# A change to a kernel

A Trainium2 kernel in Tile for eight cores. Each change is traced through the code before it is run; then its result is given, and at the end why.

## The inputs

From the reference program:

~~~python
kernel_name = 'mk_metaformer_d1_conv_nchw128_1a4910'
~~~

The reference program's inputs, by name, type and shape, before any split over the cores:

~~~text
x: bfloat16 [2, 128, 256, 256]
L0_conv_W_qkv: bfloat16 [384, 128]
L0_conv_W_out: bfloat16 [128, 128]
L0_conv_rel_height: bfloat16 [23, 32]
L0_conv_rel_width: bfloat16 [23, 32]
L0_ffn_router_w: bfloat16 [128, 8]
L0_ffn_router_b: bfloat16 [8]
L0_ffn_expert_w: bfloat16 [8, 128, 128]
L0_ffn_expert_b: bfloat16 [8, 128]
~~~

## The kernel

This version passes the check below. Parts that the changes do not touch are left out, as marked.

~~~python
import itertools
import numpy as np
import concourse.bass as bass
from concourse import mybir
from concourse.libnrt import PhysicalAddress, get_dma_mask_from_physical
from concourse.replica_groups import logical_to_physical_core_id
F32 = mybir.dt.float32
F16 = mybir.dt.float16
BF = mybir.dt.bfloat16
A = mybir.AluOpType
AF = mybir.ActivationFunctionType
AX = mybir.AxisListType.X
SCALE = 32 ** -0.5
NCH = 8
PEG = (7,)
NEG = -30000.0
LOCAL = False
X1B = 4
MODEL = False
DUTY = 5000
SL = 0.05
IDLE = {}
KEYS = (-0.2, 1.0, 0.0, 1.0, -1.0, 1.6, 1.0)
def input_shard_spec():
    return {}
def _consts():
    ident = np.eye(128, dtype=np.float32)
    e = np.zeros((128, 64), np.float32)
    mb = np.zeros((128, 2), np.float32)
    for h in range(4):
# ... lines 31 to 34 left out
        for u in range(2):
            for bb in range(10):
                if not 4 * u <= bb < 4 * u + 6:
                    mb[32 * h + 6 + bb, u] = NEG
    tie = np.tile(-1e-6 * np.arange(8, dtype=np.float32), (128, 1))
    return np.concatenate([ident, e, mb, tie], axis=1)
def _halo():
    t = np.ones((8, 128, 2), np.float32)
    t[0::4, :, 0] = 0.0
    t[3::4, :, 1] = 0.0
    return t.reshape(8 * 128, 2)
def kernel(tc, ins, outs):
    nc = tc.nc
    PE, V, S, G = nc.tensor, nc.vector, nc.scalar, nc.gpsimd
    x, out = ins["x"], outs[0]
    pid = nc.partition_id()
    sp_pid = nc.sync.partition_id()
    qd = pid % 4
    xb = (pid // 4) * 128
    row0 = qd * 64
    xf = x[:, :, :, :].rearrange("b c h w -> (b c) h w")
    with (
        tc.sbuf_pool(name="const", bufs=1) as cp,
        tc.sbuf_pool(name="big", bufs=1) as big,
        tc.sbuf_pool(name="work", bufs=2) as wk,
        tc.psum_pool(name="ps", bufs=1) as pp,
    ):
        banks = []
        def PG(dt, shape):
            return pp.tile(shape, dt, tag=banks.pop(0), name="g", bufs=1)
        def P2(dt=F32, shape=None):
            return pp.tile(shape, dt, tag=f"b{7 - next(rot) % 2}", name="g", bufs=1)
        rot = itertools.count()
        xin = big.tile([128, 68, 256], BF, name="xin")
        def band_rows(b):
            return (0, 12) if b == 0 else (8 * b + 4, 8 * b + 12)
        def load(eng, pa, n, src):
            eng.dma_start(
                out=xin[:, pa : pa + n, :], in_=xf[bass.ds(xb, 128), bass.ds(src, n), :]
            )
# ... lines 75 to 78 left out
        cst = cp.tile([128, 202], F32, name="cst")
        nc.scalar.dma_start(out=cst[:], in_=cst_d[:, :])
        halo_d = nc.inline_tensor(_halo())
        halo = cp.tile([128, 2], F32, name="halo")
        nc.sync.dma_start(out=halo[:], in_=halo_d[bass.ds(pid * 128, 128), :])
        wraw = cp.tile([128, 3, 128], BF, name="wraw")
# ... lines 85 to 87 left out
        relraw = cp.tile([18, 32], BF, name="relraw")
        nc.scalar.dma_start(out=relraw[0:9, :], in_=ins["L0_conv_rel_height"][5:22:2, :])
        nc.scalar.dma_start(out=relraw[9:18, :], in_=ins["L0_conv_rel_width"][5:22:2, :])
        woraw = cp.tile([128, 128], BF, name="woraw")
        nc.scalar.dma_start(out=woraw[:], in_=ins["L0_conv_W_out"][:, :])
        rwraw = cp.tile([128, 8], BF, name="rwraw")
        nc.scalar.dma_start(out=rwraw[:], in_=ins["L0_ffn_router_w"][:, :])
        rbraw = cp.tile([128, 8], BF, name="rbraw")
# ... lines 96 to 98 left out
        ewraw = cp.tile([128, 8, 128], BF, name="ewraw")
# ... lines 100 to 102 left out
        wl = cp.tile([128, 4, 8, 4, 32], F16, name="wl")
        G.memset(wl[:], 0.0)
        ebsel = cp.tile([128, 16, 128], BF, name="ebsel")
        G.memset(ebsel[:], 0.0)
        for b in range(1, NCH):
            pa, pb = band_rows(b)
            if b < NCH - 1:
                load(nc.sync, pa, 8, row0 + pa - 2)
            else:
                load(nc.sync, pa, 6, row0 + pa - 2)
                load(nc.sync, 66, 2, 64 * ((qd + 1) % 4))
        for t in range(16):
            nc.sync.dma_start(
                out=ebsel[8 * t : 8 * t + 8, t, :], in_=ins["L0_ffn_expert_b"][:, :]
            )
        id16 = cp.tile([128, 128], F16, name="id16")
        idb = cp.tile([128, 128], BF, name="idb")
        e16 = cp.tile([128, 64], F16, name="e16")
        inv = cp.tile([128, 128], BF, name="inv")
        V.memset(inv[:], 1.0 / 128.0)
        ones = cp.tile([128, 32], BF, name="ones")
        V.memset(ones[:], 1.0)
        eps1 = cp.tile([128, 2], F32, name="eps1")
        V.memset(eps1[:, 0:1], 1e-6)
        V.memset(eps1[:, 1:2], 1e-5)
        V.tensor_copy(id16[:], cst[:, 0:128])
        mbias = cst[:, 192:194]
        wsum = cp.tile([128, 3], F32, name="wsum")
        wc = cp.tile([128, 3, 128], F16, name="wc")
        wt = cp.tile([128, 3, 128], F16, name="wt")
        wot = cp.tile([128, 128], F16, name="wot")
        rb = cp.tile([128, 8], F32, name="rb")
        rel4 = cp.tile([18, 4, 32], F16, name="rel4")
        relbd = cp.tile([128, 4, 18], F16, name="relbd")
        V.memset(relbd[:], 0.0)
        wlb = cp.tile([128, 4, 18], F16, name="wlb")
        rwx = cp.tile([128, 9], F16, name="rwx")
        ewc = cp.tile([128, 8, 128], F16, name="ewc")
        def setup_qkv():
            V.tensor_reduce(wsum[:], wraw[:], axis=AX, op=A.add)
            V.tensor_scalar_mul(wsum[:], wsum[:], -1.0 / 128.0)
            for j in range(3):
                V.tensor_scalar(
                    wc[:, j, :], wraw[:, j, :], wsum[:, j : j + 1], SCALE if j == 0 else 1.0,
                    op0=A.add, op1=A.mult,
                )
            pt = P2(F16, [128, 3, 128])
            for j in range(3):
                PE.transpose(out=pt[:, j, :], in_=wc[:, j, :], identity=id16[:])
            S.copy(wt[:], pt[:])
        def setup_rel():
            for h in range(4):
                V.tensor_copy(rel4[:, h, :], relraw[:])
            pt3 = P2(F16, [128, 18])
            PE.transpose(
                out=pt3[:], in_=rel4[:].rearrange("r h d -> r (h d)"), identity=id16[0:18, 0:18]
            )
            for h in range(4):
                V.tensor_copy(relbd[32 * h : 32 * h + 32, h, :], pt3[32 * h : 32 * h + 32, :])
            pt4 = P2(F32, [128, 4, 18])
            PE.matmul(pt4[:], lhsT=wc[:, 0, :], rhs=relbd[:], start=True, stop=True)
            V.tensor_copy(wlb[:], pt4[:])
            for i in range(4):
                V.tensor_copy(
                    wl[:, i, :, :, 0:6],
                    wlb[:, :, 3 - i : 9 - i].unsqueeze(1).broadcast_to([128, 8, 4, 6]),
                )
            for jj in range(8):
                u, j = jj // 4, jj % 4
                cp_op = S.copy if jj % 2 else V.tensor_copy
                cp_op(
                    wl[:, :, jj, :, 6 + 4 * u : 12 + 4 * u],
                    wlb[:, :, 12 - j : 18 - j].unsqueeze(1).broadcast_to([128, 4, 4, 6]),
                )
            V.tensor_copy(e16[:], cst[:, 128:192])
        def setup_out():
            V.tensor_copy(idb[:], cst[:, 0:128])
            V.tensor_tensor(rb[:], rbraw[:], cst[:, 194:202], op=A.add)
            pt2 = P2(BF, [128, 128])
            PE.transpose(out=pt2[:], in_=woraw[:], identity=idb[:])
            S.copy(wot[:], pt2[:])
            pt5 = P2(F32, [128, 8])
            PE.matmul(pt5[:], lhsT=inv[:], rhs=rwraw[:], start=True, stop=True)
            V.tensor_tensor(rwx[:, 0:8], rwraw[:], pt5[:], op=A.subtract)
            V.memset(rwx[:, 8:9], 1.0 / 128.0)
            for hf in range(2):
                pt6 = P2(F32, [128, 4, 128])
                es = slice(4 * hf, 4 * hf + 4)
                PE.matmul(pt6[:], lhsT=inv[:], rhs=ewraw[:, es, :], start=True, stop=True)
                V.tensor_tensor(ewc[:, es, :], ewraw[:, es, :], pt6[:], op=A.subtract)
        def rstd(var, n, eps_col, dst):
            lnv = wk.tile([128, 24], F32, name="lnv", bufs=3)
            S.activation(lnv[:, 0:n], var, AF.Ln, bias=eps1[:, eps_col : eps_col + 1])
            S.activation(dst, lnv[:, 0:n], AF.Exp, scale=-0.5)
        st8 = [dict() for _ in range(NCH)]
        def step(f, pe=0.0, needs=(), posts=(), gives=(), tag=None, hold=None, use=None, cols=0):
            return dict(f=f, pe=pe, needs=needs, posts=posts, gives=gives, tag=tag, hold=hold, use=use, cols=cols)
        def prep(c):
            d = st8[c]
            pa, pb = band_rows(c)
            nr = pb - pa
            nt = 2 * nr
            o0 = pa - 8 * c
            steps = []
            def f0():
                d["xsq"] = wk.tile([128, 12, 256], BF, name="xsq", bufs=1)
                if c == 0:
                    for r0 in range(2, 12, 2):
                        if r0 in (4, 10):
                            S.activation(d["xsq"][:, r0 : r0 + 2, :], xin[:, r0 : r0 + 2, :], AF.Square)
                        else:
                            xr = xin[:, r0 : r0 + 2, :]
                            V.tensor_tensor(d["xsq"][:, r0 : r0 + 2, :], xr, xr, op=A.mult)
                    V.tensor_tensor(d["xsq"][:, 0:2, :], xin[:, 0:2, :], xin[:, 0:2, :], op=A.mult)
                else:
                    G.tensor_tensor(d["xsq"][:, 0:nr, :], xin[:, pa:pb, :], xin[:, pa:pb, :], op=A.mult)
                d["xh"] = xh = wk.tile([128, 12, 260], F16, name="xh", bufs=2)
                V.memset(xh[:, :, 0:2], 0.0)
                V.memset(xh[:, :, 258:260], 0.0)
                if c:
                    V.tensor_copy(xh[:, 0:4, 2:258], st8[c - 1]["xh"][:, 8:12, 2:258])
            steps.append(step(f0, needs=[("xh", c - 1), ("f1", c - 1), ("fl", c - 2)],
                              posts=[("G", 0.5 * nr) if c else ("V", 1.3)], gives=[("xsq", c)]))
            def f1():
                st = PG(F32, [128, 24, 2])
                for t in range(nt):
                    r, c0 = t // 2, 128 * (t % 2)
                    PE.matmul(st[:, t, 0:1], lhsT=xin[:, pa + r, c0 : c0 + 128], rhs=inv[:, 0:1], start=True, stop=True)
                for t in range(nt):
                    r, c0 = t // 2, 128 * (t % 2)
                    PE.matmul(st[:, t, 1:2], lhsT=d["xsq"][:, r, c0 : c0 + 128], rhs=inv[:, 0:1], start=True, stop=True)
                sts = wk.tile([128, 24, 2], F32, name="sts")
                V.tensor_copy(sts[:, 0:nt, :], st[:, 0:nt, :])
                var = wk.tile([128, 24], F32, name="var")
                V.tensor_tensor(var[:, 0:nt], sts[:, 0:nt, 0], sts[:, 0:nt, 0], op=A.mult)
                V.tensor_tensor(var[:, 0:nt], sts[:, 0:nt, 1], var[:, 0:nt], op=A.subtract)
                V.tensor_scalar_max(var[:, 0:nt], var[:, 0:nt], 0.0)
                d["r16"] = r16 = wk.tile([128, 24], F16, name="r16")
                rstd(var[:, 0:nt], nt, 0, r16[:, 0:nt])
                if c == 0:
                    V.tensor_scalar_mul(r16[:, 0:4], r16[:, 0:4], halo[:, 0:1])
                if c == NCH - 1:
                    V.tensor_scalar_mul(r16[:, nt - 4 : nt], r16[:, nt - 4 : nt], halo[:, 1:2])
            steps.append(step(f1, 0.026 * 2 * nt, [("xsq", c)], [("V", 0.6, 1.1), ("A", 0.2, 0.25), ("A", 0.2, 0.25)],
                              [("r16", c), ("f1", c)], tag="g", cols=50))
            def frb(r0):
                def f():
                    rp = PG(F16, [128, 4, 256])
                    for t in range(8):
                        PE.transpose(
                            out=rp[:, t // 2, 128 * (t % 2) : 128 * (t % 2) + 128],
                            in_=d["r16"][:, 2 * r0 + t : 2 * r0 + t + 1].broadcast_to([128, 128]),
                            identity=id16[:],
                        )
                    V.tensor_tensor(
                        d["xh"][:, o0 + r0 : o0 + r0 + 4, 2:258], rp[:], xin[:, pa + r0 : pa + r0 + 4, :], op=A.mult
                    )
                return f
            if c == 0:
                steps.append(step(setup_qkv, 0.4, posts=[("V", 0.8)]))
            for r0 in range(0, nr, 4):
                steps.append(step(frb(r0), 0.55, [("r16", c)], [("V", 0.6)],
                                  [("xh", c)] if r0 + 4 >= nr else [], tag="g", cols=1024))
            def fxp():
                d["xp"] = xp = wk.tile([128, 2, 2, 132, 6], F16, name="xp")
                d["kk"] = wk.tile([128, 2, 2, 780], F16, name="kk")
                V.memset(xp[:, :, :, 130:132, :], 0.0)
                for pj in range(2):
                    for pi in range(2):
                        cp_op = G.tensor_copy
                        if c == 0 and pi + pj < 2:
                            cp_op = S.copy if pj else V.tensor_copy
                        cp_op(
                            xp[:, pi, pj, 0:130, :],
                            d["xh"][:, pi : pi + 11 : 2, pj:260:2].rearrange("p a c -> p c a"),
                        )
                d["qq"] = wk.tile([128, 8, 256], F16, name="qq")
                d["ll"] = wk.tile([128, 4, 64, 8], F16, name="ll")
            steps.append(step(fxp, needs=[("xh", c), ("fa", c - 2)], posts=[("G", 6.0 if c else 1.7)], gives=[("xp", c)]))
            if c == 0:
                steps.append(step(setup_rel, 0.3, posts=[("V", 0.8)], tag=None))
            def fq(r):
                def f():
                    qp = PG(F32, [128, 2, 256])
                    PE.matmul(qp[:], lhsT=wt[:, 0, :], rhs=d["xh"][:, 2 + r : 4 + r, 2:258], start=True, stop=True)
                    S.copy(d["qq"][:, r : r + 2, :], qp[:])
                return f
            for r in range(0, 8, 2):
                steps.append(step(fq(r), 0.27, [("xh", c), ("fa", c - 2)], [("A", 0.48)], tag="g", cols=512))
            def fl(i):
                def f():
                    xi = d["xh"][:, :, 2:258].rearrange("p r (px w) -> p r w px", w=16)
                    lp = PG(F32, [128, 8, 64])
                    for jj in range(8):
                        PE.matmul(
                            lp[:, jj, :], lhsT=wl[:, i, jj, :, :],
                            rhs=xi[:, 2 + 2 * i : 4 + 2 * i, 2 * jj : 2 * jj + 2, :], start=True, stop=True,
                        )
                    for u in range(2):
                        S.activation(
                            d["ll"][:, i, :, 4 * u : 4 * u + 4].rearrange("p s j -> p j s"),
                            lp[:, 4 * u : 4 * u + 4, :],
                            AF.Identity, bias=mbias[:, u : u + 1],
                        )
                return f
            for i in range(4):
                steps.append(step(fl(i), 0.28, [("xh", c)], [("A", 0.36), ("A", 0.36)],
                                  [("fl", c)] if i == 3 else [], tag="g", cols=512))
            def fk(pi, pj, hf):
                def f():
                    kp = PG(F32, [128, 390])
                    PE.matmul(
                        kp[:], lhsT=wt[:, 1, :],
                        rhs=d["xp"][:, pi, pj, 65 * hf : 65 * hf + 65, :], start=True, stop=True,
                    )
                    S.copy(d["kk"][:, pi, pj, 390 * hf : 390 * hf + 390], kp[:])
                return f
            for pj in range(2):
                for pi in range(2):
                    for hf in range(2):
                        steps.append(step(fk(pi, pj, hf), 0.2, [("xp", c)], [("A", 0.39)],
                                          [("kk", c, pj)] if pi + hf == 2 else [], tag="g", cols=390))
            if c == 0:
                steps.append(step(setup_out, 0.6, posts=[("V", 2.0)], gives=[("set", 0)]))
            return steps
        def attn(c):
            d = st8[c]
            R = 8 * c + 2
            steps = []
            def fv(pj, p0, eng):
                def f():
                    if p0 == 0:
                        d["vv", pj] = wk.tile([128, 16, 128], F16, name="vv", bufs=2)
                        if pj == 0:
                            d["oo"] = wk.tile([128, 8, 256], F16, name="oo", bufs=1)
                    vp = PG(F32, [128, 4, 128])
                    for px in range(4):
                        for pi in range(2):
                            PE.matmul(
                                vp[64 * pi : 64 * pi + 64, px, :],
                                lhsT=d["xp"][:, pi, pj, :, :].rearrange("p c a -> p (c a)")[:, 48 * (p0 + px) : 48 * (p0 + px) + 64],
                                rhs=wt[:, 2, :], start=True, stop=True,
                            )
                    if eng:
                        S.copy(d["vv", pj][:, p0 : p0 + 4, :], vp[:])
                    else:
                        V.tensor_copy(d["vv", pj][:, p0 : p0 + 4, :], vp[:])
                gives = [("vv", c, pj)] if p0 == 12 else []
                need = [("fa", c, pj - 2) if pj > 1 else ("fa", c - 1, pj)] if p0 == 0 else []
                return step(f, 0.36, [("xp", c)] + need, [("A", 0.48) if eng else ("V", 0.6)], gives, tag="g", cols=700)
            def fs(pj, hp, half):
                def f():
                    if half == 0:
                        if hp == 0:
                            d["ee", pj] = wk.tile([128, 4, 512], BF, name="ee", bufs=2)
                        d["s", hp] = s2 = [PG(F32, [128, 512]) for _ in range(2)]
                        for h in (2 * hp, 2 * hp + 1):
                            for pi in range(2):
                                PE.matmul(
                                    s2[h % 2][64 * pi : 64 * pi + 64, :],
                                    lhsT=e16[32 * h : 32 * h + 32, :],
                                    rhs=d["ll"][32 * h : 32 * h + 32, :, 16 * (2 * pi + pj) : 16 * (2 * pi + pj) + 16, :],
                                    start=True, stop=False, skip_group_check=True,
                                )
                    s2 = d["s", hp]
                    for px in range(8 * half, 8 * half + 8):
                        c0 = 16 * px + pj
                        for pi in range(2):
                            for h in (2 * hp, 2 * hp + 1):
                                hs = slice(32 * h, 32 * h + 32)
                                PE.matmul(
                                    s2[h % 2][64 * pi : 64 * pi + 60, :].rearrange("p (i c) -> p i c", i=4)[:, :, 8 * px : 8 * px + 8],
                                    lhsT=d["kk"][hs, pi, pj, 48 * px : 48 * px + 60],
                                    rhs=d["qq"][hs, pi : pi + 7 : 2, c0 : c0 + 15 : 2],
                                    start=False, stop=(px == 15), skip_group_check=True,
                                )
                    if half:
                        for k in range(2):
                            S.activation(d["ee", pj][:, 2 * hp + k, :], s2[k][:], AF.Exp)
                if half == 0:
                    return step(f, 0.65, [("kk", c, pj), ("fl", c), ("fa", c - 1, pj)], tag="s", hold=("s", c, pj, hp), cols=750)
                return step(f, 0.42, cols=250, posts=[("A", 0.49), ("A", 0.49)], gives=[("ee", c, pj, hp)], use=("s", c, pj, hp))
            def fa(pj, pi):
                def f():
                    ee, vv = d["ee", pj], d["vv", pj]
                    ps = slice(64 * pi, 64 * pi + 60)
                    dn = PG(F32, [128, 512])
                    av = PG(F32, [128, 512])
                    for h in range(4):
                        PE.matmul(dn[32 * h : 32 * h + 32, :], lhsT=ones[ps, :], rhs=ee[ps, h, :], start=True, stop=True)
                    for px in range(16):
                        for h in range(4):
                            PE.matmul(
                                av[32 * h : 32 * h + 32, :].rearrange("p (i c) -> p i c", i=4)[:, :, 8 * px : 8 * px + 8],
                                lhsT=vv[ps, px, 32 * h : 32 * h + 32],
                                rhs=ee[ps, h, :].rearrange("p (i c) -> p i c", i=4)[:, :, 8 * px : 8 * px + 8],
                                start=True, stop=True, skip_group_check=True,
                            )
                    ld = wk.tile([128, 512], F32, name="ld")
                    S.activation(ld[:], dn[:], AF.Ln)
                    S.activation(ld[:], ld[:], AF.Exp, scale=-1.0)
                    ov = d["oo"][:].rearrange("p (i a) (c b) -> p a i c b", a=2, b=2)
                    V.tensor_tensor(
                        ov[:, pi, :, :, pj],
                        av[:].rearrange("p (i c) -> p i c", i=4),
                        ld[:].rearrange("p (i c) -> p i c", i=4), op=A.mult,
                    )
                need = [("ee", c, pj, 0), ("ee", c, pj, 1), ("vv", c, pj), ("x1", c - 1)]
                g = [("fa", c, pj)] if pi else []
                if pi and pj:
                    g.append(("fa", c))
                return step(f, 0.75, need, [("A", 0.57), ("A", 0.57), ("V", 0.6)], g, tag="gg", cols=1900)
            def fy(r):
                def f():
                    if r == 0:
                        d["x1"] = wk.tile([128, 8, 256], F16, name="x1", bufs=X1B)
                    yp = PG(F32, [128, 2, 256])
                    PE.matmul(yp[:], lhsT=idb[:], rhs=xin[:, R + r : R + r + 2, :], start=True, stop=False)
                    PE.matmul(yp[:], lhsT=wot[:], rhs=d["oo"][:, r : r + 2, :], start=False, stop=True)
                    S.copy(d["x1"][:, r : r + 2, :], yp[:])
                return step(f, 0.53, [("fa", c), ("mm", c - X1B), ("set", 0)], [("A", 0.48)], [("x1", c)] if r == 6 else [], tag="g", cols=1024)
            for pj in range(2):
# ... lines 425 to 437 left out
        def moe1(c):
            d = st8[c]
            def f0():
                x1f = d["x1"][:].rearrange("p r w -> p (r w)")
                d["xq"] = wk.tile([128, 2048], BF, name="xq", bufs=1)
                if c < NCH - 1:
                    G.tensor_tensor(d["xq"][:], x1f, x1f, op=A.mult)
                else:
                    for k in range(4):
                        px = slice(512 * k, 512 * k + 512)
                        if k % 2:
                            S.activation(d["xq"][:, px], x1f[:, px], AF.Square)
                        else:
                            V.tensor_tensor(d["xq"][:, px], x1f[:, px], x1f[:, px], op=A.mult)
            def f1():
# ... lines 453 to 460 left out
                sg = wk.tile([128, 16, 10], F32, name="sg")
                V.tensor_copy(sg[:], sp[:])
                var = wk.tile([128, 16], F32, name="var2")
# ... lines 464 to 466 left out
                r2 = wk.tile([128, 16], F32, name="r2")
                rstd(var[:], 16, 1, r2[:])
                def b8(t):
                    return t[:].unsqueeze(2).broadcast_to([128, 16, 8])
                lg = wk.tile([128, 16, 8], F32, name="lg")
                V.tensor_tensor(lg[:], sg[:, :, 0:8], b8(r2), op=A.mult)
                V.tensor_tensor(lg[:], lg[:], rb[:].unsqueeze(1).broadcast_to([128, 16, 8]), op=A.add)
                m1 = wk.tile([128, 16], F32, name="m1")
                V.tensor_reduce(m1[:], lg[:], axis=AX, op=A.max)
                V.tensor_tensor(lg[:], lg[:], b8(m1), op=A.subtract)
                pe = wk.tile([128, 16, 8], F32, name="pe")
                S.activation(pe[:], lg[:], AF.Exp)
                l2 = wk.tile([128, 16, 8], F32, name="l2")
# ... lines 480 to 486 left out
                d["gg"] = gg = wk.tile([128, 2, 16, 8], F16, name="gg")
                V.tensor_tensor(gg[:, 0], pe[:], b8(m1), op=A.mult)
                V.tensor_tensor(gg[:, 1], gg[:, 0], b8(r2), op=A.mult)
            def fg():
                gtp = PG(F16, [128, 2, 128])
                for k in range(2):
                    PE.transpose(
                        out=gtp[:, k, :], in_=d["gg"][:, k].rearrange("p t e -> p (t e)"), identity=id16[:]
                    )
                d["gt"] = gt = wk.tile([128, 2, 128], F16, name="gt")
                V.tensor_copy(gt[:], gtp[:])
                if c in PEG:
                    return
                d["gd"] = gd = tc.dram_tile([8, 16, 128], F16, name=f"gd{c}")
                nc.sync.dma_start(out=gd[:, :, :].rearrange("e t i -> t e i"), in_=gt[:, 1, :])
# ... lines 502 to 507 left out
        NGB = 6
        def moe2(c):
            d = st8[c]
            steps = []
            def fgb(u):
                def f():
                    if u == 0:
                        d["ot"] = wk.tile([128, 2048], BF, name="ot", bufs=2)
                    d["gb", u] = gb = wk.tile([128, 8, 256], F16, name="gb", bufs=NGB)
                    nc.sync.dma_start(
                        out=gb[:],
                        in_=d["gd"][:, 2 * u : 2 * u + 2, :].rearrange("e t i -> e (t i)").partition_broadcast(128),
                    )
                prev = ("mm", c, u - NGB) if u >= NGB else ("mm", c - 1, u + 8 - NGB)
                return step(f, 0.0, [("gd", c), prev], [("D", 1.5)], [("gb", c, u)])
            def fxg(u):
                def f():
                    x1v = d["x1"][:].rearrange("p r w -> p (r w)")[:, 256 * u : 256 * u + 256]
                    V.tensor_tensor(
                        d["gb", u][:], d["gb", u][:], x1v.unsqueeze(1).broadcast_to([128, 8, 256]), op=A.mult
                    )
                return step(f, 0.0, [("gb", c, u)], [("V", 1.2)], [("xg", c, u)])
            def fgp(u):
                def f():
                    if u == 0:
                        d["ot"] = wk.tile([128, 2048], BF, name="ot", bufs=2)
                    d["gb", u] = xg = wk.tile([128, 8, 256], F16, name="gb", bufs=NGB)
                    gp = [PG(F16, [128, 8, 2, 64]) for _ in range(2)]
                    for e in range(8):
                        for t in range(2):
                            for rg in range(2):
                                rs = slice(64 * rg, 64 * rg + 64)
                                PE.transpose(
                                    out=gp[rg][:, e, t, :],
                                    in_=d["gg"][rs, 1, 2 * u + t, e : e + 1].broadcast_to([64, 128]),
                                    identity=id16[rs, rs],
                                )
                    x1v = d["x1"][:].rearrange("p r w -> p (r w)")[:, 256 * u : 256 * u + 256].rearrange(
                        "p (t i) -> p t i", t=2)
                    for rg in range(2):
                        rs = slice(64 * rg, 64 * rg + 64)
                        V.tensor_tensor(
                            xg[:].rearrange("p e (t i) -> p e t i", t=2)[:, :, :, rs], gp[rg][:],
                            x1v[:, :, rs].unsqueeze(1).broadcast_to([128, 8, 2, 64]), op=A.mult,
                        )
# ... lines 553 to 555 left out
                def f():
                    if u % 2 == 0:
                        d["y"] = PG(F32, [128, 512])
                    w = 256 * (u % 2)
                    yu = d["y"][:, w : w + 256]
                    for t in range(2):
                        PE.matmul(
                            yu[:, 128 * t : 128 * t + 128], lhsT=ebsel[:, 2 * u + t, :], rhs=d["gt"][:, 0, :],
                            start=True, stop=False, skip_group_check=True,
                        )
                    for e in range(8):
                        PE.matmul(
                            yu, lhsT=ewc[:, e, :], rhs=d["gb", u][:, e, :],
                            start=False, stop=(e == 7), skip_group_check=True,
                        )
                    if u % 2:
                        px = slice(256 * (u - 1), 256 * (u + 1))
                        V.tensor_tensor(
                            d["ot"][:, px], d["y"][:], d["x1"][:].rearrange("p r w -> p (r w)")[:, px], op=A.add
                        )
# ... lines 576 to 598 left out
        evs = [nc.dram_tensor(f"ev{c}_{p0}", [7, 128, n], BF) for c, p0, n in pieces]
        def send(c, p0, n):
            ot = st8[c]["ot"]
            if LOCAL:
# ... lines 603 to 605 left out
                )
                return
            k = pieces.index((c, p0, n))
            for arm in tc.SwitchCoreId([mybir.EngineType.Pool], n=128):
                rank = arm.logical % 8
                chip = arm.logical - rank
# ... lines 612 to 623 left out
        def write(c, p0, n, r, m):
            if LOCAL:
                return
            k = pieces.index((c, p0, n))
            a = 2048 * c + p0
            q = r % 4
            dst = out[r // 4, :, :, :].rearrange("c (q r) w -> c q (r w)", q=4)[:, q : q + m, a : a + n]
            if r:
                src = evs[k][r - 1 : r - 1 + m, :, :].rearrange("q p f -> p q f")
            else:
                src = st8[c]["ot"][:, p0 : p0 + n].unsqueeze(1)
            nc.sync.dma_start(out=dst, in_=src, cond=(sp_pid == 0))
        streams = {k: [] for k in ("prep", "attn", "moe1", "gb", "xg", "mm", "send", "write")}
        def place(name, steps, start, span):
            tot = sum(s["pe"] + 0.01 for s in steps)
            acc = 0.0
            for s in steps:
                streams[name].append((start + span * acc / tot, s))
                acc += s["pe"] + 0.01
        for c in range(NCH):
            place("prep", prep(c), c + KEYS[0], KEYS[1])
            place("attn", attn(c), c + KEYS[2], KEYS[3])
            place("moe1", moe1(c), c + KEYS[4], 0.1)
            m2 = moe2(c)
            for k in ("gb", "xg", "mm", "send", "write"):
                place(k, [s for n, s in m2 if n == k], c + KEYS[5], KEYS[6])
        NB = dict(g=1, gg=2, s=2, y=1, gb2=2)
        eng = dict(V=0.0, A=0.0, G=0.0, D=0.0, W=0.0)
        slots = {f"b{k}": 0.0 for k in range(8)}
        tok, held = {}, {}
        now, end, tick, tcols, warm, cold, hist = 0.0, 0.0, 0.0, 0, False, 0, []
        pos = {k: 0 for k in streams}
        order = []
        while True:
            best = None
            free = sorted(slots.values())
            while hist and hist[0][0] < now - 3.4:
                hist.pop(0)
            recent = sum(n for _, n in hist)
# ... lines 663 to 666 left out
            for k, l in streams.items():
# ... lines 668 to 670 left out
                nb = NB.get(s["tag"], 0)
                if nb > len(free) or any(n not in tok and n[1] >= 0 for n in s["needs"]):
                    continue
                t = max([now if s["pe"] else 0.0] + [tok.get(n, 0.0) for n in s["needs"]])
                if s["tag"] == "D":
                    t = max(t, eng["D"])
                if nb:
                    t = max(t, free[nb - 1])
                late = max(t, now)
                if k == "mm" and s["pe"] and recent < DUTY:
                    key = -9.0
                cand = (0 if late <= now + SL else late, key, k)
# ... lines 683 to 687 left out
            if MODEL and s["pe"] and t > now + 0.3:
                for q, l in streams.items():
                    if pos[q] < len(l):
                        z = l[pos[q]][1]
                        miss = [n[0] for n in z["needs"] if n not in tok and n[1] >= 0] or [n[0] for n in z["needs"] if tok.get(n, 0) > now]
                        if not miss and z["tag"]: miss = ["slot"]
                        IDLE[(q, tuple(miss))] = IDLE.get((q, tuple(miss)), 0) + t - now
            pos[k] += 1
            if s["pe"]:
                t = now = max(now, t) + s["pe"] * (1.0 if warm else 1.625)
                hist.append((now, s["cols"]))
                tcols += s["cols"]
            mine = sorted(slots, key=lambda b: (slots[b], b))[: NB.get(s["tag"], 0)]
            for b in mine:
                del slots[b]
            order.append((s["f"], mine))
            if s["hold"]:
                held[s["hold"]] = mine
                mine = []
            mine = mine + held.pop(s["use"], [])
            for e, dur, *lat in s["posts"]:
                t = max(t + 0.12, eng[e])
                eng[e] = t + dur
                t += lat[0] if lat else dur
                if e == "D":
                    t += 2.0
            end = max(end, t)
            for g in s["gives"]:
                tok[g] = t + 0.1
            for b in mine:
                slots[b] = t + 0.1
        assert all(pos[k] == len(l) for k, l in streams.items()), {k: (pos[k], len(l)) for k, l in streams.items()}
        if LOCAL:
            print("model", now, end, "cold", cold)
            if MODEL:
                print(eng, "pe", sum(s["pe"] for l in streams.values() for _, s in l))
                tot = {}
                for l in streams.values():
                    for _, s in l:
                        for e, dd, *_ in s["posts"]: tot[e] = tot.get(e, 0) + dd
                print(tot)
                for z in sorted(IDLE.items(), key=lambda z: -z[1])[:14]: print("   ", z)
                return
        def body():
            with tc.manual_schedule(engines={mybir.EngineType.PE, mybir.EngineType.SP}):
                for f, b in order:
                    banks[:] = b
                    f()
        if LOCAL:
            body()
        else:
            with tc.collective(
                replica_groups=[list(range(8))], shared_outs=[e[:, :, :] for e in evs], sems=len(pieces)
            ) as cc:
                body()
~~~

## The check

Each version is built for the chip and then run in the instruction-level simulator with its race detector on. The run must end, and the outputs must be finite and agree with the reference within bounds. A version can fail by a data race, a semaphore race, a deadlock, NaN or inf, wrong values, a read of memory that it has not written, or a refusal by the build. The simulator fills memory that was never written with NaN and refuses most reads of bytes that still belong to an earlier tile. Tile gives a tile its slot at its first write; tiles of one tag take their slots in the order in which the code first writes them, while other ready work may be reordered; a deadlock over slots is found when the kernel is built.

## Change 1, to the kernel above

~~~diff
--- before.py
+++ after.py
@@ -14,6 +14,8 @@
 NCH = 8
 PEG = (7,)
 NEG = -30000.0
+QK_LIM = (52.0 / 128.0 / 1.02) ** 16
+REL_LIM = 8.0 * 8.0 / 128.0 / 1.02
 LOCAL = False
 X1B = 4
 MODEL = False
@@ -133,6 +135,15 @@
         wot = cp.tile([128, 128], F16, name="wot")
         rb = cp.tile([128, 8], F32, name="rb")
         rel4 = cp.tile([18, 4, 32], F16, name="rel4")
+        zt = cp.tile([128, 512], F16, name="zt")
+        G.memset(zt[:], 0.0)
+        sh = tc.dram_tile([NCH, 64, 128], F16, name="sh")
+        nc.scalar.dma_start(out=sh[:, :, :].rearrange("c r x -> (c r x)").rearrange("(p f) -> p f", p=128), in_=zt[:])
+        onec = cp.tile([128, 1], F32, name="onec")
+        V.memset(onec[:], 1.0)
+        bsum = cp.tile([128, 76], F32, name="bsum")
+        okt = cp.tile([1, 77], F32, name="okt")
+        flag = cp.tile([1, 1], mybir.dt.int32, name="flag")
         relbd = cp.tile([128, 4, 18], F16, name="relbd")
         V.memset(relbd[:], 0.0)
         wlb = cp.tile([128, 4, 18], F16, name="wlb")
@@ -175,6 +186,32 @@
                     wlb[:, :, 12 - j : 18 - j].unsqueeze(1).broadcast_to([128, 4, 4, 6]),
                 )
             V.tensor_copy(e16[:], cst[:, 128:192])
+        pw = {}
+        def gram(k):
+            def f():
+                ps = P2(F32, [128, 4, 128])
+                for h in range(4):
+                    if k == 0:
+                        hs = slice(32 * h, 32 * h + 32)
+                        PE.matmul(ps[:, h, :], lhsT=wc[hs, 0, :], rhs=wc[hs, 1, :], start=True, stop=True)
+                    else:
+                        PE.matmul(ps[:, h, :], lhsT=pw[k - 1][:, h, :], rhs=pw[k - 1][:, h, :], start=True, stop=True)
+                pw[k] = wk.tile([128, 4, 128], F32, name="ld")
+                if k < 3:
+                    S.copy(pw[k][:], ps[:])
+                else:
+                    S.activation(pw[k][:], ps[:], AF.Square)
+            return f
+        def setup_flag():
+            V.tensor_reduce(bsum[:, 0:4], pw[3][:], axis=AX, op=A.add)
+            wl72 = wlb[:].rearrange("p h r -> p (h r)")
+            V.tensor_tensor(bsum[:, 4:76], wl72, wl72, op=A.mult)
+            ps = P2(F32, [128, 76])
+            PE.matmul(ps[0:1, :], lhsT=onec[:], rhs=bsum[:], start=True, stop=True)
+            V.tensor_scalar(okt[:, 0:4], ps[0:1, 0:4], QK_LIM, None, op0=A.is_le)
+            V.tensor_scalar(okt[:, 4:76], ps[0:1, 4:76], REL_LIM, None, op0=A.is_le)
+            V.tensor_reduce(okt[:, 76:77], okt[:, 0:76], axis=AX, op=A.min)
+            V.tensor_scalar(flag[:], okt[:, 76:77], -1.0, 1.0, op0=A.mult, op1=A.add)
         def setup_out():
             V.tensor_copy(idb[:], cst[:, 0:128])
             V.tensor_tensor(rb[:], rbraw[:], cst[:, 194:202], op=A.add)
@@ -197,16 +234,17 @@
         st8 = [dict() for _ in range(NCH)]
         def step(f, pe=0.0, needs=(), posts=(), gives=(), tag=None, hold=None, use=None, cols=0):
             return dict(f=f, pe=pe, needs=needs, posts=posts, gives=gives, tag=tag, hold=hold, use=use, cols=cols)
-        def prep(c):
-            d = st8[c]
-            pa, pb = band_rows(c)
+        def prep(c, d, slow=False):
+            first = c == 0 and not slow
+            par = 1 if slow else c % 2
+            pa, pb = (8 * c, 8 * c + 12) if slow else band_rows(c)
             nr = pb - pa
             nt = 2 * nr
             o0 = pa - 8 * c
             steps = []
             def f0():
                 d["xsq"] = wk.tile([128, 12, 256], BF, name="xsq", bufs=1)
-                if c == 0:
+                if first:
                     for r0 in range(2, 12, 2):
                         if r0 in (4, 10):
                             S.activation(d["xsq"][:, r0 : r0 + 2, :], xin[:, r0 : r0 + 2, :], AF.Square)
@@ -216,10 +254,10 @@
                     V.tensor_tensor(d["xsq"][:, 0:2, :], xin[:, 0:2, :], xin[:, 0:2, :], op=A.mult)
                 else:
                     G.tensor_tensor(d["xsq"][:, 0:nr, :], xin[:, pa:pb, :], xin[:, pa:pb, :], op=A.mult)
-                d["xh"] = xh = wk.tile([128, 12, 260], F16, name="xh", bufs=2)
+                d["xh"] = xh = wk.tile([128, 12, 260], F16, name=f"xh{par}", bufs=1)
                 V.memset(xh[:, :, 0:2], 0.0)
                 V.memset(xh[:, :, 258:260], 0.0)
-                if c:
+                if c and not slow:
                     V.tensor_copy(xh[:, 0:4, 2:258], st8[c - 1]["xh"][:, 8:12, 2:258])
             steps.append(step(f0, needs=[("xh", c - 1), ("f1", c - 1), ("fl", c - 2)],
                               posts=[("G", 0.5 * nr) if c else ("V", 1.3)], gives=[("xsq", c)]))
@@ -258,28 +296,30 @@
                         d["xh"][:, o0 + r0 : o0 + r0 + 4, 2:258], rp[:], xin[:, pa + r0 : pa + r0 + 4, :], op=A.mult
                     )
                 return f
-            if c == 0:
+            if first:
                 steps.append(step(setup_qkv, 0.4, posts=[("V", 0.8)]))
+                steps.append(step(gram(0), 0.3, posts=[("A", 0.5)], gives=[("pw", 0)]))
             for r0 in range(0, nr, 4):
                 steps.append(step(frb(r0), 0.55, [("r16", c)], [("V", 0.6)],
                                   [("xh", c)] if r0 + 4 >= nr else [], tag="g", cols=1024))
             def fxp():
-                d["xp"] = xp = wk.tile([128, 2, 2, 132, 6], F16, name="xp")
-                d["kk"] = wk.tile([128, 2, 2, 780], F16, name="kk")
+                d["xp"] = xp = wk.tile([128, 2, 2, 132, 6], F16, name=f"xp{par}", bufs=1)
+                d["kk"] = wk.tile([128, 2, 2, 780], F16, name=f"kk{par}", bufs=1)
                 V.memset(xp[:, :, :, 130:132, :], 0.0)
                 for pj in range(2):
                     for pi in range(2):
                         cp_op = G.tensor_copy
-                        if c == 0 and pi + pj < 2:
+                        if first and pi + pj < 2:
                             cp_op = S.copy if pj else V.tensor_copy
                         cp_op(
                             xp[:, pi, pj, 0:130, :],
                             d["xh"][:, pi : pi + 11 : 2, pj:260:2].rearrange("p a c -> p c a"),
                         )
-                d["qq"] = wk.tile([128, 8, 256], F16, name="qq")
-                d["ll"] = wk.tile([128, 4, 64, 8], F16, name="ll")
+                d["qq"] = wk.tile([128, 8, 256], F16, name=f"qq{par}", bufs=1)
+                d["ll"] = wk.tile([128, 4, 64, 8], F16, name=f"ll{par}", bufs=1)
             steps.append(step(fxp, needs=[("xh", c), ("fa", c - 2)], posts=[("G", 6.0 if c else 1.7)], gives=[("xp", c)]))
-            if c == 0:
+            if first:
+                steps.append(step(gram(1), 1.1, [("pw", 0)], posts=[("A", 0.5)], gives=[("pw", 1)]))
                 steps.append(step(setup_rel, 0.3, posts=[("V", 0.8)], tag=None))
             def fq(r):
                 def f():
@@ -287,6 +327,8 @@
                     PE.matmul(qp[:], lhsT=wt[:, 0, :], rhs=d["xh"][:, 2 + r : 4 + r, 2:258], start=True, stop=True)
                     S.copy(d["qq"][:, r : r + 2, :], qp[:])
                 return f
+            if first:
+                steps.append(step(gram(2), 1.1, [("pw", 1)], posts=[("A", 0.5)], gives=[("pw", 2)]))
             for r in range(0, 8, 2):
                 steps.append(step(fq(r), 0.27, [("xh", c), ("fa", c - 2)], [("A", 0.48)], tag="g", cols=512))
             def fl(i):
@@ -305,6 +347,8 @@
                             AF.Identity, bias=mbias[:, u : u + 1],
                         )
                 return f
+            if first:
+                steps.append(step(gram(3), 1.1, [("pw", 2)], posts=[("A", 0.5)], gives=[("pw", 3)]))
             for i in range(4):
                 steps.append(step(fl(i), 0.28, [("xh", c)], [("A", 0.36), ("A", 0.36)],
                                   [("fl", c)] if i == 3 else [], tag="g", cols=512))
@@ -317,14 +361,75 @@
                     )
                     S.copy(d["kk"][:, pi, pj, 390 * hf : 390 * hf + 390], kp[:])
                 return f
+            def fshift():
+                nc.sync.dma_start(
+                    out=d["ll"][16:128:32].rearrange("p i s j -> p (i s j)"),
+                    in_=sh[c, :, :].rearrange("(h r) x -> h (r x)", h=4),
+                )
+            if first:
+                steps.append(step(setup_flag, 0.1, [("pw", 3)], posts=[("V", 1.0)]))
+            if not slow:
+                steps.append(step(fshift, 0.0, [("fl", c)], [("D", 0.1)], [("ll", c)]))
             for pj in range(2):
                 for pi in range(2):
                     for hf in range(2):
                         steps.append(step(fk(pi, pj, hf), 0.2, [("xp", c)], [("A", 0.39)],
                                           [("kk", c, pj)] if pi + hf == 2 else [], tag="g", cols=390))
-            if c == 0:
+            if first:
                 steps.append(step(setup_out, 0.6, posts=[("V", 2.0)], gives=[("set", 0)]))
             return steps
+        def scores(d, s2, pj, hp, half):
+            if half == 0:
+                for h in (2 * hp, 2 * hp + 1):
+                    for pi in range(2):
+                        PE.matmul(
+                            s2[h % 2][64 * pi : 64 * pi + 64, :],
+                            lhsT=e16[32 * h : 32 * h + 32, :],
+                            rhs=d["ll"][32 * h : 32 * h + 32, :, 16 * (2 * pi + pj) : 16 * (2 * pi + pj) + 16, :],
+                            start=True, stop=False, skip_group_check=True,
+                        )
+            for px in range(8 * half, 8 * half + 8):
+                c0 = 16 * px + pj
+                for pi in range(2):
+                    for h in (2 * hp, 2 * hp + 1):
+                        hs = slice(32 * h, 32 * h + 32)
+                        PE.matmul(
+                            s2[h % 2][64 * pi : 64 * pi + 60, :].rearrange("p (i c) -> p i c", i=4)[:, :, 8 * px : 8 * px + 8],
+                            lhsT=d["kk"][hs, pi, pj, 48 * px : 48 * px + 60],
+                            rhs=d["qq"][hs, pi : pi + 7 : 2, c0 : c0 + 15 : 2],
+                            start=False, stop=(px == 15), skip_group_check=True,
+                        )
+        def row_max(c):
+            d = {}
+            bank = itertools.cycle([f"b{k}" for k in range(8)])
+            for s in prep(c, d, slow=True):
+                banks[:] = [next(bank)]
+                s["f"]()
+            mx = wk.tile([128, 4, 4, 2, 2], F32, name="mx", bufs=1)
+            for pj in range(2):
+                for hp in range(2):
+                    banks[:] = [next(bank), next(bank)]
+                    s2 = [PG(F32, [128, 512]) for _ in range(2)]
+                    scores(d, s2, pj, hp, 0)
+                    scores(d, s2, pj, hp, 1)
+                    for k in range(2):
+                        sf = wk.tile([128, 4, 128], F32, name="ld")
+                        V.tensor_copy(sf[:].rearrange("p i x -> p (i x)"), s2[k][:])
+                        banks[:] = [next(bank)]
+                        tp = PG(F32, [128, 4, 2, 64])
+                        for i in range(4):
+                            PE.transpose(
+                                out=tp[:, i].rearrange("p a k -> p (a k)"), in_=sf[:, i, :], identity=cst[:, 0:128]
+                            )
+                        V.tensor_reduce(mx[:, 2 * hp + k, :, :, pj], tp[:, :, :, 0:60], axis=AX, op=A.max)
+            mn = wk.tile([128, 64], F16, name="mn", bufs=1)
+            V.tensor_scalar_mul(mn[:], mx[:].rearrange("p h i a b -> p (h i a b)"), -1.0)
+            banks[:] = [next(bank)]
+            mt = PG(F16, [64, 128])
+            PE.transpose(out=mt[:], in_=mn[:], identity=id16[:])
+            ms = wk.tile([64, 128], F16, name="ms", bufs=1)
+            V.tensor_copy(ms[:], mt[:])
+            nc.sync.dma_start(out=sh[c, :, :], in_=ms[:])
         def attn(c):
             d = st8[c]
             R = 8 * c + 2
@@ -355,32 +460,13 @@
                     if half == 0:
                         if hp == 0:
                             d["ee", pj] = wk.tile([128, 4, 512], BF, name="ee", bufs=2)
-                        d["s", hp] = s2 = [PG(F32, [128, 512]) for _ in range(2)]
-                        for h in (2 * hp, 2 * hp + 1):
-                            for pi in range(2):
-                                PE.matmul(
-                                    s2[h % 2][64 * pi : 64 * pi + 64, :],
-                                    lhsT=e16[32 * h : 32 * h + 32, :],
-                                    rhs=d["ll"][32 * h : 32 * h + 32, :, 16 * (2 * pi + pj) : 16 * (2 * pi + pj) + 16, :],
-                                    start=True, stop=False, skip_group_check=True,
-                                )
-                    s2 = d["s", hp]
-                    for px in range(8 * half, 8 * half + 8):
-                        c0 = 16 * px + pj
-                        for pi in range(2):
-                            for h in (2 * hp, 2 * hp + 1):
-                                hs = slice(32 * h, 32 * h + 32)
-                                PE.matmul(
-                                    s2[h % 2][64 * pi : 64 * pi + 60, :].rearrange("p (i c) -> p i c", i=4)[:, :, 8 * px : 8 * px + 8],
-                                    lhsT=d["kk"][hs, pi, pj, 48 * px : 48 * px + 60],
-                                    rhs=d["qq"][hs, pi : pi + 7 : 2, c0 : c0 + 15 : 2],
-                                    start=False, stop=(px == 15), skip_group_check=True,
-                                )
+                        d["s", hp] = [PG(F32, [128, 512]) for _ in range(2)]
+                    scores(d, d["s", hp], pj, hp, half)
                     if half:
                         for k in range(2):
-                            S.activation(d["ee", pj][:, 2 * hp + k, :], s2[k][:], AF.Exp)
+                            S.activation(d["ee", pj][:, 2 * hp + k, :], d["s", hp][k][:], AF.Exp)
                 if half == 0:
-                    return step(f, 0.65, [("kk", c, pj), ("fl", c), ("fa", c - 1, pj)], tag="s", hold=("s", c, pj, hp), cols=750)
+                    return step(f, 0.65, [("kk", c, pj), ("ll", c), ("fa", c - 1, pj)], tag="s", hold=("s", c, pj, hp), cols=750)
                 return step(f, 0.42, cols=250, posts=[("A", 0.49), ("A", 0.49)], gives=[("ee", c, pj, hp)], use=("s", c, pj, hp))
             def fa(pj, pi):
                 def f():
@@ -641,7 +727,7 @@
                 streams[name].append((start + span * acc / tot, s))
                 acc += s["pe"] + 0.01
         for c in range(NCH):
-            place("prep", prep(c), c + KEYS[0], KEYS[1])
+            place("prep", prep(c, st8[c]), c + KEYS[0], KEYS[1])
             place("attn", attn(c), c + KEYS[2], KEYS[3])
             place("moe1", moe1(c), c + KEYS[4], 0.1)
             m2 = moe2(c)
@@ -728,11 +814,19 @@
                 print(tot)
                 for z in sorted(IDLE.items(), key=lambda z: -z[1])[:14]: print("   ", z)
                 return
-        def body():
+        def emit_steps(part):
             with tc.manual_schedule(engines={mybir.EngineType.PE, mybir.EngineType.SP}):
-                for f, b in order:
+                for f, b in part:
                     banks[:] = b
                     f()
+        def body():
+            cut = next(k for k, (f, _) in enumerate(order) if f.__name__ == "fshift")
+            emit_steps(order[:cut])
+            unsafe = nc.values_load(flag[0:1, 0:1], min_val=0, max_val=1)
+            with tc.If(unsafe != 0):
+                for c in range(NCH):
+                    row_max(c)
+            emit_steps(order[cut:])
         if LOCAL:
             body()
         else:
~~~

### Trace

1. Hunks in order.
- Constants `QK_LIM`, `REL_LIM`.
- New const tiles `zt`, `onec`, `bsum`, `okt`, `flag`; DRAM tile `sh`, zeroed by a DMA from `zt`.
- `gram(k)` and `setup_flag`: PSUM through `P2` (tags b7/b6), SBUF through tag `ld`.
- `prep` gains `d` and `slow`; tags `xh`, `xp`, `kk`, `qq`, `ll` with two slots become `xh0`/`xh1` and so on with one slot each.
- The gram steps, `setup_flag` and `fshift` join the prep stream; `fshift` writes partitions 16, 48, 80, 112 of `ll`.
- `scores` is factored out of `fs`; `row_max` is new and uses tags b0 to b7, `ld`, `mx`, `mn`, `ms`.
- `fs` needs `("ll", c)` in place of `("fl", c)`.
- `body` is cut at the first `fshift`, with `values_load` and `tc.If` between the two parts.

2. Zeroing `sh`. It holds 8·64·128 = 65536 elements; at p=128 that gives 512 per partition, which equals `zt` [128, 512]. `zt` is memset first. Any read of `sh[c]` therefore finds zeros or the `ms` of `row_max`. No unwritten read here.

3. Shape of `fshift`. The destination `d["ll"][16:128:32]` is 4 partitions of 4·64·8 = 2048 elements. The source `sh[c]` viewed as `h (r x)` is 4 by 16·128 = 2048. In `row_max`, `mx` is (h i a b) and x is 8·px+j, so the flat offset within a head is 512i+256a+128b+8px+j. `ll` has i·512+(16(2pi+pj)+px)·8+j, which is the same. Whether `e` has a nonzero row 16 is in left-out lines of `_consts`; with zeros in `sh` the product is zero either way.

4. Order of `fshift` with `fl`. `fl` writes all 128 partitions of `ll`, then `fshift` overwrites four of them, and `scores` reads them. All three name the same tile, so the tracked dependencies order them. The new need `("ll", c)` also puts `fs` after `fshift` in code order.

5. Does the cut fall after the flag exists? The prep stream is consumed in list order, and `setup_flag` is appended before `fshift` for c=0. The other closures are named `f`, `f0`, `f1`, `fg` or `setup_*` in the printed lines, so the cut is at band 0's `fshift`. `flag` is written before `values_load`.

6. Slot renaming. Band 0 uses `xh0`, band 1 `xh1`, band 2 `xh0` again: the old alternation made explicit. `f0` for c=1 copies from `st8[0]["xh"]`, which is in the other tag. The slow path always uses `xh1`, and at the cut only prep(0) has been emitted, so no band 1 tile is live. The eight slow bands then follow one another in that tag, each in code order.

7. The `ld` tag. `pw[k]` is [128,4,128] F32 = 2048 bytes, the size of the old `ld`. With two slots, `pw[2]` takes the slot of `pw[0]`, whose last reader is `gram(1)`; `pw[3]` takes that of `pw[1]`, last read by `gram(2)`. `fa`, the other user, comes after the scores and hence after the cut. No cycle.

8. Math of the grams. `gram(0)` gives the product of the query and key weights per head, `gram(1)` its Gram matrix, `gram(2)` and `gram(3)` squares of that; squaring and summing gives the sum of σ to the 16th, matching the exponent 16 in `QK_LIM`. `bsum` has 4+72 columns, all written; `ps[0:1, :]` is written by the `onec` matmul before it is read. Operands are legal: SBUF in, PSUM F32 out.

9. PE writes of `gram(0)`, by hand. `ps = P2(F32, [128, 4, 128])` is 2048 bytes per partition, exactly one bank, b7 or b6. For h=0: `hs` = 0:32, output columns 0 to 127 over all 128 partitions. For h=1: `hs` = 32:64, columns 128 to 255. h=2: 64:96, columns 256 to 383. h=3: 96:128, columns 384 to 511. `PE.matmul(ps[:, h, :], lhsT=wc[hs, 0, :], rhs=wc[hs, 1, :], ...)` thus runs on row tiles 0, 32, 64 and 96 of the array, K=32, F16 operands, with four back-to-back instructions and no consumer between them.

10. Do these four writes exclude each other? The Trainium skill's page "TensorE: Matmul & The Clock Gate" states that matmuls on distinct row groups run concurrently, starting about 4 ns apart. With N=128 each streams for at least 53 ns, so all four overlap. The page "PSUM — Partial Sum Buffer" states that different row tiles cannot access one PSUM bank at the same time, that software must keep them apart, and that such writes into one bank and quadrant raise a collision at 4 or more columns. Here there are 128 columns, and all four quadrants are shared. Disjoint columns do not help, since the rule is by bank and quadrant.

11. Does anything order them? Between two TensorE instructions Tile gives queue order only, and queue order is not exclusion across row tiles. The surrounding code separates row tiles: `s2[h % 2]` gives heads 2hp and 2hp+1 separate banks, and `gp[rg]` in `fgp` gives each 64-row half its own bank. In `fa` the row half is fixed by `pi`, and each call takes its own `dn` and `av`; the heads there differ by column tile. `gram(0)` puts four row tiles in one tile.

12. `gram(1)` to `gram(3)` have K=128 from `pw[k - 1][:, h, :]`, the full array, so they serialise. `setup_flag` and `setup_rel` also have one matmul per row position per bank.

13. `row_max`, if it is taken. `scores` keeps the same two banks per head pair. `tp` [128,4,2,64] F32 is one bank, filled by full-height transposes of `sf`, whose rows 60 to 63 the `e16` matmul wrote. Its eight bank tags rotate, and every allocation waits only on instructions earlier in code order, so slots cannot form a cycle there.

14. Held banks. `setup_out` uses b7/b6 through `P2` while `fs` may hold two banks. Which banks the model picks depends partly on left-out lines, so no claim is made.

15. Space. `zt` adds 1024 bytes; `bsum`, `okt`, `mx`, `mn` and `ms` add about 1.3 KB. The printed tiles come to about 205 KB in decimal bytes against about 212,800, so there is room beyond 5 KiB.

16. Weighing. Index maps, slots, cut position and flag dataflow close. What stays open is `gram(0)`: it runs on every core regardless of the flag, early in the kernel, with four concurrent row tiles writing one PSUM bank. The forecast is a PSUM bank conflict, in the data-race class. The remaining doubt is whether the checker models collisions between two writes of the same engine.

Verdict before the run: it fails with a data race (chance of passing: 27 in 100).

### Result

The version failed with a data race.

~~~text
concourse.bass_interp.WorkerRaceCondition: Worker process crashed during simulation: 1 (exit code 1), 2 (exit code 1), 3 (exit code 1), 4 (exit code 1), 5 (exit code 1), 6 (exit code 1), 7 (exit code 1), 8 (exit code 1)
Worker 1 raised bass_rust.PsumBankConflict: PSUM bank conflict (core 0): PE WRITE(g_284) and the earlier PE WRITE(g_284) both use PSUM bank 2, partitions 0-31, and nothing orders them: the earlier instruction is PE instruction #104 and engine PE is only synchronized with PE instructions through #0. PSUM collision: two Tensor Engine matmuls from different row tiles (stationary operands at SBUF partitions 0 and 32, tiling mode 32x128) write the same PSUM bank quadrant (partitions 0-127 and 0-127) without ordering. The PE array runs different row tiles of one tiling mode concurrently; on trn2 thi [cut]
Prior Instruction I-285 :  PE Matmult out=[dt.float32@g_284_set:[[512, 128], [1, 128]]] in=[dt.float16@wc_178_set+128:[[384, 32], [1, 128]], dt.float16@wc_178_set:[[384, 32], [1, 128]]] start_tensor_calc=True stop_tensor_calc=True tile_size=(32, 128) tile_position=(0, 0) ldweights=False  layer=timed_kernel
Current Instruction I-286 :  PE Matmult out=[dt.float32@g_284_set+128:[[512, 128], [1, 128]]] in=[dt.float16@wc_178_set+12416:[[384, 32], [1, 128]], dt.float16@wc_178_set+12288:[[384, 32], [1, 128]]] start_tensor_calc=True stop_tensor_calc=True tile_size=(32, 128) tile_position=(32, 0) ldweights=False  layer=timed_kernel
Prior Instruction Traceback:
File "kernel.py", line 836, in kernel
body()
File "kernel.py", line 824, in body
emit_steps(order[:cut])
File "kernel.py", line 821, in emit_steps
f()
File "kernel.py", line 196, in f
PE.matmul(ps[:, h, :], lhsT=wc[hs, 0, :], rhs=wc[hs, 1, :], start=T
~~~

## Trying a fix

Steps 9 to 11 found it. I-285 and I-286 are heads 0 and 1 of `gram(0)`, at tile positions (0, 0) and (32, 0), both writing `g_284` in PSUM bank 2. Here each row tile can be given its own bank, or an evacuation before that bank's next write.

~~~diff
--- before.py
+++ after.py
@@ -190,12 +190,15 @@
         def gram(k):
             def f():
+                pw[k] = wk.tile([128, 4, 128], F32, name="ld")
+                if k == 0:
+                    for h in range(4):
+                        hs = slice(32 * h, 32 * h + 32)
+                        ph = P2(F32, [128, 128])
+                        PE.matmul(ph[:], lhsT=wc[hs, 0, :], rhs=wc[hs, 1, :], start=True, stop=True)
+                        S.copy(pw[k][:, h, :], ph[:])
+                    return
                 ps = P2(F32, [128, 4, 128])
                 for h in range(4):
-                    if k == 0:
-                        hs = slice(32 * h, 32 * h + 32)
-                        PE.matmul(ps[:, h, :], lhsT=wc[hs, 0, :], rhs=wc[hs, 1, :], start=True, stop=True)
-                    else:
-                        PE.matmul(ps[:, h, :], lhsT=pw[k - 1][:, h, :], rhs=pw[k - 1][:, h, :], start=True, stop=True)
-                pw[k] = wk.tile([128, 4, 128], F32, name="ld")
+                    PE.matmul(ps[:, h, :], lhsT=pw[k - 1][:, h, :], rhs=pw[k - 1][:, h, :], start=True, stop=True)
                 if k < 3:
                     S.copy(pw[k][:], ps[:])
~~~

Heads 0 and 1 now write different banks through `P2`. Heads 2 and 3 reuse those tags only after the `S.copy` of heads 0 and 1 has read them, so every pair in one bank is ordered. No SBUF is added and the step costs stay. `rot` advances three more times, which swaps b7 and b6 for the later setup tiles. What remains is a fault the race hid, in `values_load`, `row_max`, or a `P2` tile meeting a bank held by `fs`. Chance of passing: 72 in 100.

The patched version passed the check.

The run confirms that evacuating each head of `gram(0)` through the two `P2` tags clears the bank conflict, and that no further fault shows under the check; the patched version was not run on a chip. The patch cures the fault and keeps the whole change. The run does not prove the hunks one by one. Nothing printed shows whether `flag` was set in the run, so the pass does not show that the arm with `row_max` was executed.

## Why change 1 failed

The rule stands in the message and in the Trainium skill's page "PSUM — Partial Sum Buffer": two row tiles may not access one bank at the same time, and software must separate them. Before the change, the printed row-split matmuls had a bank per row tile, as in `s2[h % 2]`.

A chip would be harmed. The PSUM page reports this case measured on trn2: error 1004 from 4 fp32 columns per matmul.

The trace in hindsight. The forecast was right, by the real cause; steps 9 to 11 decided it. Step 16's doubt, whether two writes of one engine are checked, is settled: they are.

Step 6 claims more than the printed code shows where it says "at the cut only prep(0) has been emitted". `order` merges all streams, and the `fv` steps need only `("xp", c)`, with the other need waived for band 0; the lines that put the attention steps in order are left out. Its conclusion "no band 1 tile is live" still holds: all prep steps go into one stream that is taken in list order, so band 1's `f0` and `fxp` come after band 0's `fshift`, which is the cut.

Step 5 misses a closure name: `fxp` is also a printed step. The cut is still at band 0's `fshift`, because the search is for that name. Step 7 calls `fa` the other user of `ld`, but `row_max` uses that tag too, through `sf`. It is emitted at the cut, after `setup_flag`, so the last readers of the gram tiles come before it in code order and no cycle arises.

The bank choice that step 14 left open caused no deadlock in the patched version, which passed.

To carry over. When a new loop issues matmuls of one tiling mode whose stationary operands start at different 32-partition rows, check that each row tile writes its own PSUM bank or quadrant, or that a wait or an explicit drain separates the writes; disjoint columns of one bank and quadrant, and queue order under Tile, do not separate them.
